# A change to a kernel

A Trainium2 kernel in raw Bass. Each change is traced through the code before it is run; then its result is given, and at the end why.

## The inputs

From the reference program:

~~~python
kernel_name = 'mk_decoder_postln_d2_seqx_r8_b56c59'
~~~

The reference program's inputs, by name, type and shape:

~~~text
x: float32 [16, 64, 128]
ctx_1024: float32 [16, 64, 128]
mask_Bx1x1xS2_ik0: int32 [16, 1, 1, 64]
L0_attn_wq: float32 [128, 128]
L0_attn_bq: float32 [128]
L0_attn_wk: float32 [128, 128]
L0_attn_bk: float32 [128]
L0_attn_wv: float32 [128, 128]
L0_attn_bv: float32 [128]
L0_attn_wp: float32 [128, 128]
L0_attn_bp: float32 [128]
L0_xattn_Wq: float32 [128, 128]
L0_xattn_bq: float32 [128]
L0_xattn_Wk: float32 [128, 128]
L0_xattn_bk: float32 [128]
L0_xattn_Wv: float32 [128, 128]
L0_xattn_bv: float32 [128]
L0_xattn_Wo: float32 [128, 128]
L0_xattn_bo: float32 [128]
L0_ffn_gate_w: float32 [8, 128]
L0_ffn_wg: float32 [8, 512, 128]
L0_ffn_wu: float32 [8, 512, 128]
L0_ffn_wd: float32 [8, 128, 512]
L1_attn_W_qkv: float32 [128, 3072]
L1_attn_W_out: float32 [1024, 128]
L1_xattn_Wq: float32 [128, 128]
L1_xattn_Wk: float32 [128, 128]
L1_xattn_Wv: float32 [128, 128]
L1_xattn_Wo: float32 [128, 128]
L1_ffn_W_fc: float32 [512, 128]
L1_ffn_ln_w: float32 [512]
L1_ffn_ln_b: float32 [512]
L1_ffn_W_proj: float32 [128, 512]
~~~

## The kernel

This version passes the check below. Parts that the changes do not touch are left out, as marked.

~~~python
from contextlib import ExitStack
import numpy as np
import concourse.bass as bass
from concourse import mybir
F32 = mybir.dt.float32
BF16 = mybir.dt.bfloat16
F32R = mybir.dt.float32r
I32 = mybir.dt.int32
U32 = mybir.dt.uint32
ALU = mybir.AluOpType
ACT = mybir.ActivationFunctionType
AX = mybir.AxisListType
P = 128
BATCH, SEQ = 16, 64
NT = BATCH * SEQ // P
HEADS = 16
DH = 8
DW = 64
PAIRS = HEADS // 2
EXPERTS, INNER = 8, 512
CH = INNER // P
BANK = 512
LN_EPS = 1e-5
C_ID, C_COS, C_SIN, C_HEAD, C_CAUSAL, C_IOTA, C_FILL0, C_FILL1, C_ONES, C_HALF, C_END = (
    0, 128, 192, 256, 264, 328, 336, 464, 592, 720, 722)
CAUSAL_FILL = -(2.0 ** 100)
def bf16_parts(value):
    parts, rest = [], np.float32(value)
    for _ in range(3):
        bits = np.array(rest, np.float32).view(np.uint32)
        part = np.array(bits & np.uint32(0xFFFF0000), np.uint32).view(np.float32)
        parts.append(float(part))
        rest = np.float32(rest - part)
    assert float(rest) == 0.0
    return parts
# ... lines 36 to 53 left out
def decoder_kernel(nc, A, out):
    with ExitStack() as ctx:
        def sb(name, shape, dt=F32):
            return ctx.enter_context(nc.sbuf_tensor(name, shape, dt))
        def sem(name):
            return ctx.enter_context(nc.semaphore(name))
        running = {}
        class Mark:
            def __init__(self, name, total=0):
                if name not in running:
                    running[name] = [sem(name), 0]
                self.sem, self.base = running[name]
                running[name][1] += total
            def at(self, n):
                return self.sem, self.base + n
        def bc(ap, axis, n):
            shape = list(ap.shape)
            shape.insert(axis, n)
            return ap.unsqueeze(axis).to_broadcast(shape)
        table = nc.inline_tensor(constants(), "shape_constants").ap()
        PS = ctx.enter_context(nc.psum_tensor("banks", [P, 8, BANK], F32))
        B_S, B_PT, B_Y, B_OX, B_K, B_Q = 0, 2, 4, 5, 6, 7
        cst = sb("cst", [P, C_END])
        X = sb("X", [P, NT, P])
        XR = sb("XR", [P, NT, P])
        XT = sb("XT", [P, NT * P])
        CT = sb("CT", [P, NT * P])
        WT = sb("WT", [P, 12, P])
        PR = sb("PR", [P, 2, HEADS * SEQ])
        PT = sb("PT", [P, 2, PAIRS, P])
        WQKV = sb("WQKV", [P, 3 * HEADS * DW])
        WOUT = sb("WOUT", [P, PAIRS, P])
        FCW = sb("FCW", [P, 2, CH, P])
        FCT = sb("FCT", [P, 2, CH, P])
# ... lines 88 to 98 left out
        QS = sb("QS", [P, 3, 2, P])
        TMP = sb("TMP", [P, 2, 4, SEQ])
        TC = sb("TC", [P, 2, 4, SEQ])
        TS = sb("TS", [P, 2, 4, SEQ])
        KT = sb("KT", [P, 2, 2, SEQ])
        KB = sb("KB", [P, 2, 2, 8, SEQ])
        VB = sb("VB", [P, 3, PAIRS, 2, 2, DH + 1])
# ... lines 106 to 109 left out
        R = sb("R", [P, 2, P])
# ... lines 111 to 127 left out
        U = sb("U", [P, 10240])
        XS = sb("XS", [P, 2, NT * P], F32R)
        WS = sb("WS", [P, 2, 3, 2, BANK], F32R)
        HS = sb("HS", [P, 2, 2, CH, BANK], F32R)
        ident = cst[:, C_ID:C_ID + P]
        def region(start, size, pattern=None, **k):
            v = U[:, start:start + size]
            return v.rearrange(pattern, **k) if pattern else v
        RAWW = region(0, 1536, "p (w f) -> p w f", w=12)
        CTXR = region(1536, 1024, "p (t f) -> p t f", t=NT)
        mki = region(2560, 512).bitcast(I32).rearrange("p (t k) -> p t k", t=NT)
        mri = U[0:6, 3072:3584].bitcast(I32).rearrange("p (t k) -> p t k", t=NT)
        RAW = region(4096, 6144, "p (n w i) -> p n w i", n=4, w=3)
        SG = PR[:, 0, :].rearrange("p (k t) -> p k t", k=2)
        HF = PR[:, 1, :].rearrange("p (k t) -> p k t", k=2)
        YE = PT[:, 1].rearrange("p r q -> p (r q)")[:, 0:BANK]
        FA = PT[:, 0].rearrange("p (n c) q -> p n (c q)", n=2)
        QK = region(0, 4096, "p (n c u t) -> p n c u t", n=2, c=2, u=PAIRS)
        VW = region(4096, 6144, "p (n b u a d) -> p n b u a d", n=3, b=2, u=PAIRS, a=2)
        YW = [XR, WT[:, 0:PAIRS, :]]
        FH = region(0, 1024, "p (n i) -> p n i", n=2)
        FN = region(1024, 1024, "p (n i) -> p n i", n=2)
        FT = region(2048, 1024, "p (n c t) -> p n c t", n=2, c=CH)
# ... lines 151 to 169 left out
        WNAMES = ["L0_attn_wq", "L0_attn_wk", "L0_attn_wv", "L0_attn_wp",
# ... lines 171 to 173 left out
        class Transposes:
            def __init__(self, name, groups, banks):
                self.groups, self.banks = groups, banks
                self.mm, self.copied = sem(name + "_transposed"), [sem(name + "_copied_act"), sem(name + "_copied_dve")]
            def pe(self, pe, some=None):
                for g in some or range(len(self.groups)):
                    waits, blocks, _ = self.groups[g]
                    for s, v in waits:
                        pe.wait_ge(s, v)
                    last = g - len(self.banks)
                    if last >= 0:
                        pe.wait_ge(self.copied[last % 2], last // 2 + 1)
                    bank = self.banks[g % len(self.banks)]
                    for n, (src, k) in enumerate(blocks):
                        m = pe.transpose(PS[:, bank, n * P:n * P + k], src, ident[0:k, 0:k])
                    m.then_inc(self.mm, 1)
            def copies(self, eng, part, some=None):
                for g in some or range(len(self.groups)):
                    if g % 2 != part:
                        continue
                    _, blocks, dst = self.groups[g]
                    eng.wait_ge(self.mm, g + 1)
                    src = PS[:, self.banks[g % len(self.banks)], 0:sum(k for _, k in blocks)]
                    if part == 0:
                        eng.activation(dst, src, ACT.Copy).then_inc(self.copied[0], 1)
                    else:
                        eng.tensor_copy(dst, src).then_inc(self.copied[1], 1)
            def done(self, eng, n=None):
                n = len(self.groups) if n is None else n
                eng.wait_ge(self.copied[0], (n + 1) // 2)
                if n > 1:
                    eng.wait_ge(self.copied[1], n // 2)
        def x_group(g):
            return ([(s_cst, 16), (s_x, 16)], [(X[:, 4 * g + j, :], P) for j in range(4)], XT[:, BANK * g:BANK * (g + 1)])
        def w_group(g):
            return ([(s_w, 16 * 9)] if g else [(s_w0, 16 * 4)], [(RAWW[:, 4 * g + j, :], P) for j in range(4)],
                    WT[:, 4 * g:4 * g + 4, :].rearrange("p w f -> p (w f)"))
        def c_group(g):
            return ([(s_ctx, 16)], [(CTXR[:, 4 * g + j, :], P) for j in range(4)], CT[:, BANK * g:BANK * (g + 1)])
        first = Transposes("first", [x_group(0), w_group(0), x_group(1)], [0, 1, 2])
        later = Transposes("later", [c_group(0), c_group(1), w_group(1), w_group(2),
                                      ([], [(gw[:, :], 8)], gwT[:, :])], [2, 3, 5])
        fct = Transposes("ternary", [([(s_tern, 1 + n)], [(FCW[:, n, c, :], P) for c in range(CH)],
                                      FCT[:, n, :, :].rearrange("p c f -> p (c f)")) for n in range(2)], [6, 7])
        class Norm:
            def __init__(self, name):
                self.r = Mark("residual_summed", 0 if name == "experts" else NT)
                self.st = Mark("stats_made", NT)
                self.mv = Mark("variance_made", NT)
                self.ve = Mark("eps_added", NT)
                self.rstd = Mark("rstd_made", NT)
                self.ln = Mark("normed", NT)
                self.xmm = Mark("x_transposed", NT)
                self.xev = Mark("xT_copied", NT)
                self.xr = Mark("bias_added", NT)
            def stats(self, dve, i, src):
                dve.bn_stats(stats[:, i % 2, :], src).then_inc(self.st.sem, 1)
                dve.wait_ge(*self.st.at(i + 1))
                dve.bn_aggr(mv[:, i % 2, :], stats[:, i % 2, :]).then_inc(self.mv.sem, 1)
            def rsqrt(self, pool, i):
                pool.wait_ge(*self.mv.at(i + 1))
                pool.tensor_scalar(ve[:, i % 2, :], mv[:, i % 2, 1:2], LN_EPS, None, ALU.add).then_inc(self.ve.sem, 1)
                pool.wait_ge(*self.ve.at(i + 1))
                pool.tensor_tensor(rstd[:, i % 2, :], ve[:, i % 2, :], half[:, :], ALU.pow).then_inc(self.rstd.sem, 1)
            def apply(self, dve, i, src):
                dve.wait_ge(*self.rstd.at(i + 1))
                dve.tensor_scalar(X[:, i, :], src, mv[:, i % 2, 0:1], rstd[:, i % 2, :],
                                  ALU.subtract, ALU.mult).then_inc(self.ln.sem, 1)
                dve.wait_ge(*self.ln.at(i + 1))
        class Stage:
            def none(self, eng, job):
                pass
# ... lines 246 to 250 left out
            def qkw_copies(self, eng, part, job):
                pass
# ... lines 253 to 263 left out
            def x_act(self, act, job):
                i = job.i
                act.wait_ge(*self.norm.xmm.at(i + 1))
                act.activation(XT[:, i * P:(i + 1) * P], PS[:, B_OX, 2 * P:3 * P], ACT.Copy).then_inc(self.norm.xev.sem, 1)
# ... lines 268 to 277 left out
            def ln_dve(self, dve, job):
                self.norm.apply(dve, job.i, R[:, job.i % 2, :])
            def rsqrt_pool(self, pool, job):
                self.norm.rsqrt(pool, job.i)
            def max_dve(self, dve, job):
                i, n = job.i, job.n
                dve.wait_ge(*self.s_mm.at(i + 1))
                s = PS[:, B_S:B_S + 2, :].rearrange("q g (h k) -> q (g h) k", k=SEQ)
                dve.tensor_reduce(mx[:, n % 2, :], s, AX.X, ALU.max).then_inc(self.max.sem, 1)
                dve.wait_ge(*self.max.at(i + 1))
                if job.ago(2):
                    dve.wait_ge(*job.ago(2).p_used())
# ... lines 290 to 297 left out
            def exp_act(self, act, job):
                act.wait_ge(*self.sub.at(job.i + 1))
                p = PR[:, job.n % 2, :]
                act.activation(p, p, ACT.Exp, scale=self.scale).then_inc(self.exp.sem, 1)
# ... lines 302 to 310 left out
            def pt_act(self, act, job):
                i, n = job.i, job.n
                if job.ago(2):
                    act.wait_ge(*job.ago(2).pt_used())
                for m in range(2):
                    act.wait_ge(*self.t_mm.at(2 * i + m + 1))
                    act.activation(PT[:, n % 2, 4 * m:4 * m + 4, :].rearrange("p r q -> p (r q)"),
                                   PS[:, B_PT + m, :], ACT.Copy).then_inc(self.pt.sem, 1)
            def p_used(self, i):
                return self.t_mm.at(2 * i + 2)
            def pt_read(self, i, m):
                return self.pt.at(2 * i + m + 1)
            def s_read(self, i):
                return self.sub.at(i + 1)
        class Narrow(Stage):
            def __init__(self, name, w, src, rope=False, bias=None, fill=None, row=None, next_row=None):
                self.w, self.src, self.rope, self.bias, self.fill = w, src, rope, bias, fill
                self.row, self.next_row, self.scale = row, next_row, float(DH) ** -0.5
                r = NT if rope else 0
                self.k_mm, self.q_mm, self.v_mm = Mark("k_projected", NT), Mark("q_projected", NT), Mark("v_projected", NT)
                self.tmpk, self.tmpq, self.cosd, self.shuf, self.sind = (
                    Mark("k_copied", r), Mark("q_copied", r), Mark("times_cos", r), Mark("pairs_swapped", r), Mark("times_sin", r))
                self.k_ready, self.q_ready, self.v_ready = Mark("k_ready", NT), Mark("q_ready", NT), Mark("v_ready", NT)
                self.kb, self.s_mm = Mark("k_blocks_made", 2 * NT), Mark("scored", NT)
                self.max, self.sub, self.exp = Mark("row_max_made", NT), Mark("max_subtracted", NT), Mark("exponentials_made", NT)
                self.t_mm, self.pt, self.pv = Mark("p_transposed", 2 * NT), Mark("pT_copied", 2 * NT), Mark("v_weighed", NT)
                self.rec, self.yn, self.y_mm = Mark("reciprocals_made", NT), Mark("y_normalized", NT), Mark("y_transposed", NT)
                self.yt, self.o_mm = Mark("yT_copied", NT), Mark("y_projected", NT)
                self.norm = Norm(name)
            def pt_used(self, i):
                return self.pv.at(i + 1)
            def y_read(self, i):
                return self.yn.at(i + 1)
            def qk_read(self, i):
                return [(self.tmpk if self.rope else self.k_ready).at(i + 1), (self.tmpq if self.rope else self.q_ready).at(i + 1)]
# ... lines 346 to 404 left out
            def v_read(self, i):
                return [self.v_ready.at(i + 1)]
            def y_pe(self, pe, job):
                i, n = job.i, job.n
                pe.wait_ge(*self.yn.at(i + 1))
                if job.ago(2):
                    pe.wait_ge(*job.ago(2).x_read())
                if job.before:
                    pe.wait_ge(*job.before.r_read())
                pe.transpose(PS[:, B_OX, 0:P], ysb[:, n % 2, :], ident).then_inc(self.y_mm.sem, 1)
            def o_pe(self, pe, job):
                pe.wait_ge(*self.yt.at(job.i + 1))
                pe.matmul(PS[:, B_OX, P:2 * P], yT[:, job.n % 2, :], WT[:, self.w + 3, :],
                          start=True, stop=True).then_inc(self.o_mm.sem, 1)
# ... lines 419 to 506 left out
            def kt_used(self, i):
                return self.kb.at(2 * i + 2)
# ... lines 509 to 524 left out
            def blocks_pool(self, pool, job):
                i, n = job.i, job.n
                pool.wait_ge(*self.k_ready.at(i + 1))
                if job.ago(2):
                    pool.wait_ge(*job.ago(2).kb_used())
                for g in range(2):
                    pool.tensor_tensor(KB[:, n % 2, g], bc(KT[:, n % 2, g, :], 1, 8),
                                       bc(cst[:, C_HEAD:C_HEAD + 8], 2, SEQ), ALU.mult).then_inc(self.kb.sem, 1)
            def kb_used(self, i):
                return self.s_mm.at(i + 1)
# ... lines 535 to 543 left out
            def bias_pool(self, pool, job):
                if self.next_row is not None:
                    i = job.i
                    if i == 0:
                        pool.wait_ge(s_b[1], 16 * NB)
                    pool.wait_ge(*self.norm.ln.at(i + 1))
                    pool.tensor_tensor(XR[:, i, :], X[:, i, :], rowb[:, self.next_row, :], ALU.add).then_inc(self.norm.xr.sem, 1)
        class Wide(Stage):
            wide = True
            def __init__(self, name):
                self.scale, self.row = float(DW) ** -0.5, None
                self.f_mm, self.f_act, self.f_dve = Mark("wide_projected"), Mark("wide_copied_act"), Mark("wide_copied_dve")
                self.s_mm = Mark("scored", NT)
                self.max, self.sub, self.exp = Mark("row_max_made", NT), Mark("max_subtracted", NT), Mark("exponentials_made", NT)
                self.sum, self.rec, self.pn = Mark("wide_summed", NT), Mark("reciprocals_made", NT), Mark("wide_p_normalized", NT)
                self.t_mm, self.pt, self.pv = Mark("p_transposed", 2 * NT), Mark("pT_copied", 2 * NT), Mark("v_weighed", 2 * NT)
                self.yt, self.o_mm = Mark("yT_copied", 2 * NT), Mark("y_projected", NT)
                self.norm = Norm(name)
            def pt_used(self, i):
                return self.pv.at(2 * i + 2)
            def y_read(self, i):
                return self.yt.at(2 * i + 2)
            def kt_used(self, i):
                return self.s_mm.at(i + 1)
            kb_used = kt_used
            def v_read(self, i):
                return self.fills_read(self.v_fill(i) + 1)
            def fills_read(self, f):
                return [self.f_act.at(f // 2 + 1), self.f_dve.at((f + 1) // 2)]
            def qk_read(self, i):
                return self.fills_read(self.qk_fill(i) + 3)
            def qk_fill(self, i):
                return 6 * i - 2 if i else 0
            def v_fill(self, i):
                return 6 * i + 8 if i < NT - 1 else 6 * NT - 2
            def fill(self, pe, f):
                if f >= 2:
                    pe.wait_ge(*self.fills_read(f - 2)[f % 2])
                return B_K + f % 2
# ... lines 583 to 640 left out
            def va_pe(self, pe, job):
                self.weigh(pe, job, 0)
            def vb_pe(self, pe, job):
                self.weigh(pe, job, 1)
# ... lines 645 to 655 left out
            def copy(self, eng, part, o, s):
                return eng.activation(o, s, ACT.Copy) if part == 0 else eng.tensor_copy(o, s)
# ... lines 658 to 677 left out
            def ya_act(self, act, job, m=0):
                i, n = job.i, job.n
                act.wait_ge(*self.pv.at(2 * i + m + 1))
                if i >= 2:
                    act.wait_ge(*self.o_mm.at(i - 1))
                act.activation(YW[n % 2][:, 4 * m:4 * m + 4, :].rearrange("p u q -> p (u q)"),
                               PS[:, B_Y, :], ACT.Copy).then_inc(self.yt.sem, 1)
            def yb_act(self, act, job):
                self.ya_act(act, job, 1)
# ... lines 687 to 695 left out
            def norm_pool(self, pool, job):
                i, n = job.i, job.n
                pool.wait_ge(*self.rec.at(i + 1))
                s = PR[:, n % 2, :].rearrange("q (h k) -> q h k", k=SEQ)
                pool.tensor_tensor(s, s, bc(rs[:, n % 2, :], 2, SEQ), ALU.mult).then_inc(self.pn.sem, 1)
        class Ternary(Stage):
            def __init__(self, name):
                self.row = None
                self.abs, self.gsum, self.thr, self.low = (
                    Mark("magnitudes_summed"), Mark("magnitude_totals_made"), Mark("thresholds_made"), Mark("negatives_found"))
                self.h_mm, self.gelu, self.st, self.mv = (
                    Mark("hidden_projected"), Mark("gelu_made"), Mark("hidden_stats_made"), Mark("hidden_variance_made"))
                self.ve, self.rstd, self.n = Mark("hidden_eps_added"), Mark("hidden_rstd_made"), Mark("hidden_normed")
                self.t_mm, self.ht, self.o_mm = Mark("hidden_transposed"), Mark("hiddenT_copied"), Mark("ternary_projected")
                self.norm = Norm(name)
            def s_read(self, i):
                return self.gelu.at(i + 1)
            def magnitudes(self, dve):
                dve.wait_ge(s_fc, 64)
                for n in range(2):
                    dve.tensor_reduce(gam[:, n:n + 1], FCW[:, n].rearrange("p c f -> p (c f)"), AX.X, ALU.add,
                                      apply_absolute_value=True).then_inc(self.abs.sem, 1)
            def totals(self, pe, bank_read):
                pe.wait_ge(*bank_read)
                pe.wait_ge(*self.abs.at(2))
                pe.matmul(PS[:, 6, 0:2], cst[:, C_ONES:C_ONES + P], gam[:, 0:2], start=True, stop=True)\
                    .then_inc(self.gsum.sem, 1)
# ... lines 723 to 746 left out
            def t_pe(self, pe, job):
                pass
            def pt_act(self, act, job):
                pass
            def max_dve(self, dve, job):
                pass
            def exp_act(self, act, job):
                i = job.i
                act.wait_ge(*self.h_mm.at(i + 1))
                if i >= 2:
                    act.wait_ge(*self.n.at(i - 1))
                act.activation(FH[:, i % 2, :], PS[:, B_S + i % 2, :], ACT.Gelu).then_inc(self.gelu.sem, 1)
            def sum_dve(self, dve, job):
                i = job.i
                dve.wait_ge(*self.gelu.at(i + 1))
                dve.bn_stats(hst[:, i % 2, 0:6], FH[:, i % 2, :]).then_inc(self.st.sem, 1)
                dve.wait_ge(*self.st.at(i + 1))
                dve.bn_aggr(hst[:, i % 2, 8:10], hst[:, i % 2, 0:6]).then_inc(self.mv.sem, 1)
            def hidden_pool(self, pool, job):
                i = job.i
                pool.wait_ge(*self.mv.at(i + 1))
                pool.tensor_scalar(hst[:, i % 2, 12:13], hst[:, i % 2, 9:10], LN_EPS, None, ALU.add).then_inc(self.ve.sem, 1)
                pool.wait_ge(*self.ve.at(i + 1))
                pool.tensor_tensor(hst[:, i % 2, 13:14], hst[:, i % 2, 12:13], half[:, :], ALU.pow).then_inc(self.rstd.sem, 1)
# ... lines 771 to 791 left out
                if i >= 2:
                    act.wait_ge(*self.o_mm.at(i - 1))
                for c in range(CH):
                    m = act.activation(FT[:, i % 2, c, :], PS[:, B_PT, P * c:P * (c + 1)], ACT.Identity,
                                       bias=lnwb[:, 1, c:c + 1], scale=lnwb[:, 0, c:c + 1])
                m.then_inc(self.ht.sem, 1)
            def o_pe(self, pe, job):
                i = job.i
                pe.wait_ge(*self.ht.at(i + 1))
                if job.before:
                    pe.wait_ge(*job.before.r_read())
                if job.ago(2) and job.ago(2).stage is not self:
                    pe.wait_ge(*job.ago(2).x_read())
                for c in range(CH):
                    m = pe.matmul(PS[:, B_OX, P:2 * P], FT[:, i % 2, c, :], FCT[:, 1, c, :], start=(c == 0), stop=(c == CH - 1))
                m.then_inc(self.o_mm.sem, 1)
            def x_pe(self, pe, job):
                pass
            def x_act(self, act, job):
                pass
        class Tile:
            def __init__(self, stage, i, n, stream):
                self.stage, self.i, self.n, self.stream = stage, i, n, stream
            def ago(self, k):
                return self.stream[self.n - k] if self.n >= k else None
            @property
            def before(self):
                return self.ago(1)
            @property
            def after(self):
                return self.stream[self.n + 1] if self.n + 1 < len(self.stream) else None
            @property
            def after2_any(self):
                return self.stream[self.n + 2] if self.n + 2 < len(self.stream) else None
            @property
            def after2(self):
                t = self.after2_any
                return t if t and not isinstance(t.stage, Ternary) and not t.stage.wide else None
            def p_used(self):
                return self.stage.p_used(self.i)
            def pt_used(self):
                return self.stage.pt_used(self.i)
            def pt_read(self, m):
                return self.stage.pt_read(self.i, m)
            def s_read(self):
                return self.stage.s_read(self.i)
            def y_read(self):
                return self.stage.y_read(self.i)
            def v_read(self):
                return self.stage.v_read(self.i)
            def kt_used(self):
                return self.stage.kt_used(self.i)
            def kb_used(self):
                return self.stage.kb_used(self.i)
            def x_read(self):
                return self.stage.norm.xev.at(self.i + 1)
            def r_read(self):
                return self.stage.norm.r.at(self.i + 1)
        def stream_of(*stages):
            tiles = []
            for st in stages:
                for i in range(NT):
                    tiles.append(Tile(st, i, len(tiles), tiles))
            return tiles
        DEPTH = 6
        def at(tiles, j):
            return tiles[j] if 0 <= j < len(tiles) else None
        def stream_pe(pe, tiles, extra):
            for j in range(len(tiles) + DEPTH):
                a = at(tiles, j - 2)
                if a:
                    a.stage.s_pe(pe, a)
                y = at(tiles, j - 5)
                if y:
                    y.stage.y_pe(pe, y)
                b = at(tiles, j - 1)
                if b:
                    b.stage.qkw_pe(pe, b)
                b = at(tiles, j)
                if b:
                    b.stage.qk_pe(pe, b)
                if a:
                    a.stage.v_pe(pe, a)
                extra(pe, j, False)
                t = at(tiles, j - 3)
                if t:
                    t.stage.t_pe(pe, t)
                v = at(tiles, j - 4)
                if v and (v.stage.wide or (y and y.stage.wide)):
                    v.stage.va_pe(pe, v)
                if y:
                    y.stage.o_pe(pe, y)
                if v and not (v.stage.wide or (y and y.stage.wide)):
                    v.stage.va_pe(pe, v)
                if v:
                    v.stage.vb_pe(pe, v)
                x = at(tiles, j - 6)
                if x:
                    x.stage.x_pe(pe, x)
                extra(pe, j, True)
        def stream_act(act, tiles, extra):
            for j in range(len(tiles) + DEPTH):
                y = at(tiles, j - 5)
                if y:
                    y.stage.y_act(act, y)
                b, q, v = at(tiles, j), at(tiles, j - 1), at(tiles, j - 2)
                if q:
                    q.stage.qkw_copies(act, 0, q)
                if b:
                    b.stage.qk_act(act, b)
                if v:
                    v.stage.vw_copies(act, 0, v)
                    v.stage.v_act(act, v)
                extra(act, j, False)
                t = at(tiles, j - 3)
                if t:
                    t.stage.pt_act(act, t)
                w = at(tiles, j - 4)
                if w:
                    w.stage.ya_act(act, w)
                if v:
                    v.stage.exp_act(act, v)
                if w:
                    w.stage.yb_act(act, w)
                x = at(tiles, j - 6)
                if x:
                    x.stage.x_act(act, x)
                extra(act, j, True)
        def stream_dve(dve, tiles, extra):
            for j in range(len(tiles) + DEPTH):
                y = at(tiles, j - 5)
                if y:
                    y.stage.y_dve(dve, y)
                x = at(tiles, j - 6)
                if x:
                    x.stage.ln_dve(dve, x)
                t = at(tiles, j - 3)
                if t:
                    t.stage.sum_dve(dve, t)
                v = at(tiles, j - 2)
                if v:
                    v.stage.max_dve(dve, v)
                if t and isinstance(t.stage, Ternary):
                    t.stage.hidden_dve(dve, t)
                b, q = at(tiles, j), at(tiles, j - 1)
                if q:
                    q.stage.qkw_copies(dve, 1, q)
                early = v and v.stage.wide
                if b and early:
                    b.stage.qk_dve(dve, b)
                if v:
                    v.stage.vw_copies(dve, 1, v)
                extra(dve, j, False)
                if y:
                    y.stage.r_dve(dve, y)
                if b and not early:
                    b.stage.qk_dve(dve, b)
                extra(dve, j, True)
        def stream_pool(pool, tiles):
            for j in range(len(tiles) + DEPTH):
                b = at(tiles, j - 1)
                if b:
                    b.stage.blocks_pool(pool, b)
                b = at(tiles, j)
                if b:
                    b.stage.cos_pool(pool, b)
                t = at(tiles, j - 3)
                if t:
                    t.stage.norm_pool(pool, t)
                    t.stage.hidden_pool(pool, t)
                y = at(tiles, j - 5)
                if y:
                    y.stage.rsqrt_pool(pool, y)
                x = at(tiles, j - 6)
                if x:
                    x.stage.bias_pool(pool, x)
        def nothing(eng, j, late):
            pass
        ROUNDS = [(0, 0), (1, 0), (0, 1), (1, 1)] + [(e, h) for e in range(2, EXPERTS) for h in range(2)]
        STEPS = 4 * len(ROUNDS)
        LAST = STEPS + 6
        def down_step(m):
            return m + 7 - min(4, max(0, (m - 8) // 12))
        def turn_step(k):
            return down_step(4 * k + 3) + 2
        class Experts:
            def __init__(self, prev):
                self.prev = prev
                self.gate_mm, self.gate_read = Mark("logits_made"), Mark("logits_copied")
                self.top, self.topi = Mark("logits_sorted"), Mark("experts_ranked")
                self.diff, self.e2, self.den = Mark("logit_difference_made"), Mark("second_exponential_made"), Mark("pair_sum_made")
                self.p1, self.p2, self.oh, self.comb = (
                    Mark("first_weight_made"), Mark("second_weight_made"), Mark("choices_made"), Mark("expert_weights_made"))
                self.g_mm, self.u_mm, self.silu, self.mul = (
                    Mark("gates_projected"), Mark("ups_projected"), Mark("silu_made"), Mark("hidden_made"))
                self.d_mm, self.acc = Mark("downs_projected"), Mark("expert_added")
                self.w_mm, self.w_hi, self.w_lo = (
                    Mark("expert_weights_transposed"), Mark("weights_high_made"), Mark("weights_low_made"))
                self.x_hi, self.x_lo = Mark("x_high_made"), Mark("x_low_made")
                self.h_hi, self.h_lo = Mark("hidden_high_made"), Mark("hidden_low_made")
                self.y_cp, self.y_mm = Mark("expert_output_copied"), Mark("expert_output_transposed")
                self.norm = Norm("experts")
            PARTS = ((0, 0), (0, 1), (1, 0))
            def weights_free(self, eng, g):
                e, w = g // 3, g % 3
                if e >= 2:
                    steps = 4 * (ROUNDS.index((e - 2, 1)) + 1)
                    eng.wait_ge(*(self.g_mm, self.u_mm, self.d_mm)[w].at(steps))
            def weights_pe(self, pe, g):
                e = g // 3
                if g % 3 == 0:
                    pe.wait_ge(s_raw[e % 4], 48 * (e // 4 + 1))
                if g >= 2:
                    pe.wait_ge(*self.w_lo.at(g - 1))
                for c in range(CH):
                    m = pe.transpose(PS[:, 6 + g % 2, P * c:P * (c + 1)], RAW[:, e % 4, g % 3, P * c:P * (c + 1)], ident)
                m.then_inc(self.w_mm.sem, 1)
            def weights_act(self, act, g):
                act.wait_ge(*self.w_mm.at(g + 1))
                self.weights_free(act, g)
                act.activation(WS[:, g // 3 % 2, g % 3, 0, :], PS[:, 6 + g % 2, :], ACT.Copy).then_inc(self.w_hi.sem, 1)
            def weights_dve(self, dve, g):
                dve.wait_ge(*self.w_hi.at(g + 1))
                w = WS[:, g // 3 % 2, g % 3]
                dve.tensor_tensor(w[:, 1, :], PS[:, 6 + g % 2, :], w[:, 0, :], ALU.subtract).then_inc(self.w_lo.sem, 1)
            def later_weights(self, n):
                for e in range(2, EXPERTS):
                    steps = 4 * (ROUNDS.index((e - 2, 1)) + 1)
                    if n == steps + (4 if e == 3 else 1):
                        return [3 * e, 3 * e + 1]
                    if n == down_step(steps - 1) + 1:
                        return [3 * e + 2]
                return []
            def gate_up(self, pe, n):
                k, c = n // 4, n % 4
                e, h = ROUNDS[k]
                if c == 0:
                    pe.wait_ge(*self.w_lo.at(3 * e + 2))
                    pe.wait_ge(*self.x_lo.at(h + 1))
                if n >= 2:
                    pe.wait_ge(*self.silu.at(n - 1))
                    pe.wait_ge(*self.mul.at(n - 1))
                for bank, w, s in ((n % 2, 0, self.g_mm), (2 + n % 2, 1, self.u_mm)):
                    for q, (a, b) in enumerate(self.PARTS):
                        m = pe.matmul(PS[:, bank, :], WS[:, e % 2, w, a, P * c:P * (c + 1)], XS[:, b, BANK * h:BANK * (h + 1)],
                                      start=(q == 0), stop=(q == 2))
                    m.then_inc(s.sem, 1)
            def down(self, pe, m):
                k, c = m // 4, m % 4
                pe.wait_ge(*self.h_lo.at(m + 1))
                if c == 0:
                    pe.wait_ge(*self.w_lo.at(3 * ROUNDS[k][0] + 3))
                if c == 0 and k >= 2:
                    pe.wait_ge(*self.acc.at(4 * (k - 1)))
                for q, (a, b) in enumerate(self.PARTS):
                    t = pe.matmul(PS[:, 4 + k % 2, :], WS[:, ROUNDS[k][0] % 2, 2, a, P * c:P * (c + 1)], HS[:, k % 2, b, c, :],
                                  start=(c == 0 and q == 0), stop=(c == CH - 1 and q == 2))
                t.then_inc(self.d_mm.sem, 1)
            def turn_pe(self, pe, k):
                pe.wait_ge(*self.y_cp.at(k + 1))
                for t in range(4):
                    m = pe.transpose(PS[:, 4 + k % 2, P * t:P * (t + 1)], YE[:, P * t:P * (t + 1)], ident)
                m.then_inc(self.y_mm.sem, 1)
            def turn_act(self, act, k):
                act.wait_ge(*self.d_mm.at(4 * k + 4))
                if k >= 1:
                    act.wait_ge(*self.y_mm.at(k))
                act.activation(YE, PS[:, 4 + k % 2, :], ACT.Copy).then_inc(self.y_cp.sem, 1)
            def step_pe(self, pe, n):
                if n == 0:
                    last = pre[-1]
                    pe.wait_ge(*last.s_read())
                    pe.wait_ge(*last.pt_read(1))
                if n < STEPS:
                    self.gate_up(pe, n)
                for m in range(STEPS):
                    if down_step(m) == n:
                        self.down(pe, m)
                for k in range(len(ROUNDS)):
                    if turn_step(k) == n:
                        self.turn_pe(pe, k)
                for g in self.later_weights(n):
                    if g == 6:
                        pe.wait_ge(*self.gate_read.at(1))
                    self.weights_pe(pe, g)
                if n == 60:
                    fc.totals(pe, self.w_lo.at(3 * EXPERTS))
            def step_act(self, act, n):
                if n < STEPS:
                    act.wait_ge(*self.g_mm.at(n + 1))
                    if n >= 2:
                        act.wait_ge(*self.mul.at(n - 1))
                    act.activation(SG[:, n % 2, :], PS[:, n % 2, :], ACT.Silu).then_inc(self.silu.sem, 1)
                if 1 <= n <= STEPS:
                    self.hidden_high(act, n - 1)
                for k in range(len(ROUNDS)):
                    if turn_step(k) == n + 1:
                        self.turn_act(act, k)
                for g in self.later_weights(n):
                    self.weights_act(act, g)
                if n == 9:
                    act.wait_ge(*self.diff.at(1))
                    act.activation(pk[:, 1, :], pk[:, 0, :], ACT.Exp).then_inc(self.e2.sem, 1)
            def step_dve(self, dve, n):
                if n < STEPS:
                    dve.wait_ge(*self.silu.at(n + 1))
                    dve.wait_ge(*self.u_mm.at(n + 1))
                    if n >= 2:
                        dve.wait_ge(*self.h_lo.at(n - 1))
                    dve.tensor_tensor(HF[:, n % 2, :], PS[:, 2 + n % 2, :], SG[:, n % 2, :], ALU.mult).then_inc(self.mul.sem, 1)
                if 1 <= n <= STEPS:
                    self.hidden_low(dve, n - 1)
                for g in self.later_weights(n):
                    self.weights_dve(dve, g)
                for k in range(len(ROUNDS)):
                    if turn_step(k) == n - 1:
                        self.accumulate(dve, k)
                if n == STEPS + 2:
                    self.norms(dve, 0)
                if n == 10:
                    self.route(dve)
                if n == 50:
                    fc.magnitudes(dve)
                if n == 62:
                    fc.quantize(dve)
            def x_high(self, act, h):
                act.wait_ge(*self.prev.xev.at(4 * h + 4))
                act.activation(XS[:, 0, BANK * h:BANK * (h + 1)], XT[:, BANK * h:BANK * (h + 1)], ACT.Copy)\
                   .then_inc(self.x_hi.sem, 1)
            def x_low(self, dve, h):
                dve.wait_ge(*self.x_hi.at(h + 1))
                x = slice(BANK * h, BANK * (h + 1))
                dve.tensor_tensor(XS[:, 1, x], XT[:, x], XS[:, 0, x], ALU.subtract).then_inc(self.x_lo.sem, 1)
            def pe(self, pe):
                pe.wait_ge(*self.prev.xev.at(NT))
                pe.wait_ge(*self.w_lo.at(6))
                for t in range(NT):
                    m = pe.matmul(PS[:, 6, 8 * t:8 * t + 8], XT[:, P * t:P * (t + 1)], gwT[:, :], start=True, stop=True)
                m.then_inc(self.gate_mm.sem, 1)
                for n in range(EARLY, LAST):
                    self.step_pe(pe, n)
                fct.pe(pe)
                for i in range(NT):
                    pe.wait_ge(*self.norm.ln.at(i + 1))
                    if i >= 2:
                        pe.wait_ge(*self.norm.xev.at(i - 1))
                    pe.transpose(PS[:, i % 2, 0:P], X[:, i, :], ident).then_inc(self.norm.xmm.sem, 1)
                pe.wait_ge(*self.norm.xev.at(NT))
            def hidden_high(self, act, n):
                k, c = n // 4, n % 4
                act.wait_ge(*self.mul.at(n + 1))
                if k >= 2:
                    act.wait_ge(*self.d_mm.at(n - 7))
                act.activation(HS[:, k % 2, 0, c, :], HF[:, n % 2, :], ACT.Copy).then_inc(self.h_hi.sem, 1)
            def hidden_low(self, dve, n):
                k, c = n // 4, n % 4
                dve.wait_ge(*self.h_hi.at(n + 1))
                dve.tensor_tensor(HS[:, k % 2, 1, c, :], HF[:, n % 2, :], HS[:, k % 2, 0, c, :], ALU.subtract)\
                   .then_inc(self.h_lo.sem, 1)
            def act(self, act):
                self.x_high(act, 1)
                for n in range(EARLY, LAST):
                    self.step_act(act, n)
                fct.copies(act, 0)
                for i in range(NT):
                    act.wait_ge(*self.norm.xmm.at(i + 1))
                    act.activation(XT[:, i * P:(i + 1) * P], PS[:, i % 2, 0:P], ACT.Copy).then_inc(self.norm.xev.sem, 1)
            def largest(self, dve):
                dve.wait_ge(*self.gate_mm.at(1))
                dve.tensor_copy(lg[:, :, :].rearrange("p t e -> p (t e)"), PS[:, 6, 0:8 * NT]).then_inc(self.gate_read.sem, 1)
                dve.wait_ge(*self.gate_read.at(1))
                for t in range(NT):
                    dve.max(top[:, t, :], lg[:, t, :]).then_inc(self.top.sem, 1)
                dve.wait_ge(*self.top.at(NT))
                dve.tensor_tensor(pk[:, 0, :], top[:, :, 1], top[:, :, 0], ALU.subtract).then_inc(self.diff.sem, 1)
            def route(self, dve):
                for t in range(NT):
                    dve.max_index(topi[:, t, :], top[:, t, :], lg[:, t, :]).then_inc(self.topi.sem, 1)
                dve.wait_ge(*self.topi.at(NT))
                dve.tensor_copy(topf[:, :, :], topi[:, :, 0:2]).then_inc(self.topi.sem, 1)
                dve.wait_ge(*self.e2.at(1))
                dve.tensor_scalar(pk[:, 2, :], pk[:, 1, :], 1.0, None, ALU.add).then_inc(self.den.sem, 1)
                dve.wait_ge(*self.den.at(1))
                dve.reciprocal(pk[:, 2, :], pk[:, 2, :]).then_inc(self.p1.sem, 1)
                dve.wait_ge(*self.p1.at(1))
                dve.tensor_tensor(pk[:, 3, :], pk[:, 1, :], pk[:, 2, :], ALU.mult).then_inc(self.p2.sem, 1)
                dve.wait_ge(*self.p2.at(1))
                dve.wait_ge(*self.topi.at(NT + 1))
                for r in range(2):
                    dve.tensor_tensor(comb[:, r], bc(cst[:, C_IOTA:C_IOTA + 8], 1, NT), bc(topf[:, :, r], 2, 8),
                                      ALU.is_equal).then_inc(self.oh.sem, 1)
                dve.wait_ge(*self.oh.at(2))
                for r in range(2):
                    dve.tensor_tensor(comb[:, r], comb[:, r], bc(pk[:, 2 + r, :], 2, 8), ALU.mult).then_inc(self.oh.sem, 1)
                dve.wait_ge(*self.oh.at(4))
                dve.tensor_tensor(comb[:, 0], comb[:, 0], comb[:, 1], ALU.add).then_inc(self.comb.sem, 1)
                dve.wait_ge(*self.comb.at(1))
            def accumulate(self, dve, k):
                dve.wait_ge(*self.y_mm.at(k + 1))
                e, h = ROUNDS[k]
                if k >= 1:
                    dve.wait_ge(*self.acc.at(4 * k))
                for j in range(4):
                    t = 4 * h + j
                    dve.scalar_tensor_tensor(XR[:, t, :], PS[:, 4 + k % 2, P * j:P * (j + 1)], comb[:, 0, t, e:e + 1],
                                             (X if e == 0 else XR)[:, t, :], ALU.mult, ALU.add).then_inc(self.acc.sem, 1)
            def dve(self, dve):
                self.largest(dve)
                self.x_low(dve, 1)
                for n in range(EARLY, LAST):
                    self.step_dve(dve, n)
                fct.copies(dve, 1)
                self.norms(dve, 1)
            def norms(self, dve, h):
                norm = self.norm
                dve.wait_ge(*self.acc.at(4 * (len(ROUNDS) - 1 + h)))
                for i in range(4 * h, 4 * h + 4):
                    dve.bn_stats(st8[:, i, :], XR[:, i, :]).then_inc(norm.st.sem, 1)
                for i in range(4 * h, 4 * h + 4):
                    dve.wait_ge(*norm.st.at(i + 1))
                    dve.bn_aggr(mv8[:, i, :], st8[:, i, :]).then_inc(norm.mv.sem, 1)
                dve.wait_ge(*norm.rstd.at(4 * h + 4))
                for i in range(4 * h, 4 * h + 4):
                    dve.tensor_scalar(X[:, i, :], XR[:, i, :], mv8[:, i, 0:1], rstd8[:, i, :],
                                      ALU.subtract, ALU.mult).then_inc(norm.ln.sem, 1)
            def pool(self, pool):
                pool.wait_ge(*self.w_mm.at(3 * EXPERTS))
                pool.memset(VW, 0.0).then_inc(s_wz, 1)
                norm = self.norm
                for h in range(2):
                    t = slice(4 * h, 4 * h + 4)
                    pool.wait_ge(*norm.mv.at(4 * h + 4))
                    pool.tensor_scalar(ve8[:, t, :], mv8[:, t, 1:2], LN_EPS, None, ALU.add).then_inc(norm.ve.sem, 4)
                    pool.wait_ge(*norm.ve.at(4 * h + 4))
                    pool.tensor_tensor(rstd8[:, t, :], ve8[:, t, :], bc(half[:, :], 1, 4), ALU.pow).then_inc(norm.rstd.sem, 4)
        a0 = Narrow("self0", 0, XT, rope=True, bias=0, row=0, next_row=1)
        a0.res, a0.input = Mark("first_residual_made"), None
        a1 = Narrow("cross0", 4, CT, bias=1, fill=0, row=1)
        a1.res, a1.input = a0.norm.xr, a0.norm
        moe = Experts(a1.norm)
        wide = Wide("wide")
        wide.input = moe.norm
        a2 = Narrow("cross1", 8, CT, fill=1)
        a2.input = wide.norm
        fc = Ternary("ternary")
        fc.input = a2.norm
        pre, post = stream_of(a0, a1), stream_of(wide, a2, fc)
        NB = 6
        DRAIN = len(pre)
        FIRST = {18: ([], [0]), 19: ([1], [2]), 20: ([3], [4]), 21: ([5], [6])}
        EARLY = 7
        def first_steps(j, late, prepare, step, eng):
            if j == 18 and not late:
                prepare(eng, 0)
            if j in FIRST:
                for n in FIRST[j][late]:
                    step(eng, n)
        def pre_pe(pe, j, late):
            if j == 1 and not late:
                later.pe(pe)
            if j == DRAIN and not late:
                for s in pre[-1].stage.qk_read(NT - 1):
                    pe.wait_ge(*s)
            if not late and j - DRAIN in (0, 1, 2):
                for g in (2 * (j - DRAIN), 2 * (j - DRAIN) + 1):
                    moe.weights_pe(pe, g)
            first_steps(j, late, lambda pe, h: None, moe.step_pe, pe)
        def pre_act(act, j, late):
            if j == 1 and not late:
                later.copies(act, 0)
            if not late and j - DRAIN in (0, 1, 2):
                for g in (2 * (j - DRAIN), 2 * (j - DRAIN) + 1):
                    moe.weights_act(act, g)
            first_steps(j, late, moe.x_high, moe.step_act, act)
        def masks(dve):
            dve.wait_ge(s_m, 16 * 5)
            dve.tensor_scalar(mk[:, :, :], mki[:, :, :], 0.0, 1.0, ALU.is_equal, ALU.subtract).then_inc(s_mk0, 1)
            dve.wait_ge(s_mk0, 1)
            dve.tensor_scalar(mk[:, :, :], mk[:, :, :], -1.0, None, ALU.mult).then_inc(s_mk0, 1)
            dve.tensor_scalar(mrb[:, :, :], mri[:, :, :], 0.0, None, ALU.is_equal).then_inc(s_mk, 1)
            dve.wait_ge(s_mk0, 2)
        def pre_dve(dve, j, late):
            if j == 1 and not late:
                later.copies(dve, 1)
            if j == 2 and not late:
                masks(dve)
            if not late and j - DRAIN in (0, 1, 2):
                for g in (2 * (j - DRAIN), 2 * (j - DRAIN) + 1):
                    moe.weights_dve(dve, g)
            first_steps(j, late, moe.x_low, moe.step_dve, dve)
        def load_biases(eng, b):
            w, o = (("L0_attn_b", "p"), ("L0_xattn_b", "o"))[b]
            for n, x in enumerate("qk"):
                for r in range(2):
                    eng.dma_start(qkb[64 * r:64 * r + 64, b, n, :], A[w + x].rearrange("(g p) -> p g", g=2),
                                  allow_slow_non_contiguous=True).then_inc(s_b[b], 16)
            eng.dma_start(bvc[:, b:b + 1], A[w + "v"].rearrange("(p o) -> p o", o=1)).then_inc(s_b[b], 16)
            eng.dma_start(rowb[:, b, :], A[w + o].partition_broadcast(P)).then_inc(s_b[b], 16)
        @block.sync
        def _(sp):
            def load(dst, src, s, **k):
                sp.dma_start(dst, src, **k).then_inc(s, 16)
            load(X[:, :, :], A["x"].rearrange("(t b) s f -> (b s) t f", b=2), s_x)
            for n in range(4):
                load(RAWW[:, n, :], A[WNAMES[n]], s_w0)
            load(CTXR[:, :, :], A["ctx_1024"].rearrange("(t b) s f -> (b s) t f", b=2), s_ctx)
            for n in range(4, 12):
                load(RAWW[:, n, :], A[WNAMES[n]], s_w)
            load(gw[:, :], A["L0_ffn_gate_w"], s_w)
            load_biases(sp, 1)
            mask = A["mask_Bx1x1xS2_ik0"].rearrange("(t b) x y k -> b (x y) t k", b=2)
            for b in range(2):
                load(mki[64 * b:64 * b + 64, :, :], mask[b].to_broadcast([64, NT, SEQ]), s_m)
            for j in range(3):
                load(mri[2 * j:2 * j + 2, :, :], mask[:, 0], s_m)
            def load_expert(e):
                for w, name in enumerate(("L0_ffn_wg", "L0_ffn_wu")):
                    load(RAW[:, e % 4, w].rearrange("p (c h) -> p c h", c=CH),
                         A[name][e].rearrange("(c i) h -> i c h", c=CH), s_raw[e % 4])
                load(RAW[:, e % 4, 2], A["L0_ffn_wd"][e], s_raw[e % 4])
            for e in range(4):
                load_expert(e)
            load(WQKV[:, :], A["L1_attn_W_qkv"], s_wide)
            load(WOUT[:, :, :], A["L1_attn_W_out"].rearrange("(u p) f -> p u f", p=P), s_wide)
            load(FCW[:, 0], A["L1_ffn_W_fc"].rearrange("(c i) f -> i c f", c=CH), s_fc)
            load(FCW[:, 1].rearrange("p c f -> p (c f)"), A["L1_ffn_W_proj"], s_fc)
            for n, name in enumerate(("L1_ffn_ln_w", "L1_ffn_ln_b")):
                load(lnwb[:, n, :], A[name].rearrange("(c p) -> p c", c=CH), s_fc, allow_slow_non_contiguous=True)
            for e in range(4, EXPERTS):
                sp.wait_ge(*moe.w_mm.at(3 * (e - 3)))
                load_expert(e)
            out_v = out.rearrange("(t b) s f -> (b s) t f", b=2)
            for i in range(NT):
                sp.wait_ge(*fc.norm.ln.at(i + 1))
                sp.dma_start(out_v[:, i, :], X[:, i, :]).then_inc(s_out, 16)
            sp.wait_ge(s_out, 16 * NT)
        @block.gpsimd
        def _(pool):
            pool.memset(half[:, :], -0.5).then_inc(s_half, 1)
            pool.memset(QS[:, :, :, :], 0.0).then_inc(s_z, 1)
            pool.memset(VB[:, :, :, :, :, :], 0.0).then_inc(s_z, 1)
            pool.wait_ge(s_cst, 16)
            pool.wait_ge(s_z, 2)
            for b in range(2):
                for a in range(2):
                    pool.tensor_copy(VB[:, :, :, b, a, DH], bc(cst[:, C_HALF + a:C_HALF + a + 1], 1, 3).to_broadcast([P, 3, PAIRS]))\
                        .then_inc(s_z, 1)
            pool.wait_ge(s_half, 1)
            pool.wait_ge(s_x, 16)
            pool.wait_ge(s_b[0], 16 * NB)
            stream_pool(pool, pre)
            moe.pool(pool)
            stream_pool(pool, post)
        @block.scalar
        def _(act):
            act.dma_start(cst[:, :], table).then_inc(s_cst, 16)
            load_biases(act, 0)
            first.copies(act, 0)
            act.wait_ge(s_b[0], 16 * NB)
            stream_act(act, pre, pre_act)
            moe.act(act)
            act.wait_ge(s_fc, 64)
            stream_act(act, post, nothing)
        @block.vector
        def _(dve):
            dve.wait_ge(s_cst, 16)
            dve.tensor_copy(idb[:, :], ident).then_inc(s_bf, 1)
            dve.tensor_copy(caus[:, :], cst[:, C_CAUSAL:C_CAUSAL + SEQ]).then_inc(s_bf, 1)
            dve.wait_ge(s_bf, 2)
            dve.tensor_copy(fills[:, :, :], cst[0:6, C_FILL0:C_FILL0 + 2 * P].rearrange("p (l q) -> p l q", l=2))\
               .then_inc(s_bfc, 1)
            first.copies(dve, 1)
            stream_dve(dve, pre, pre_dve)
            moe.dve(dve)
            stream_dve(dve, post, nothing)
        @block.tensor
        def _(pe):
            first.pe(pe)
            first.done(pe)
            pe.wait_ge(s_bfc, 1)
            stream_pe(pe, pre, pre_pe)
            moe.pe(pe)
            stream_pe(pe, post, nothing)
def kernel(**inputs):
    import concourse.bacc as _bacc
    from concourse.bass_utils import run_bass_kernel_spmd as _run
    nc = _bacc.Bacc("TRN2", target_bir_lowering=False, num_devices=1)
    arrays, args = {}, {}
    for name in inputs:
        a = np.ascontiguousarray(inputs[name])
        arrays[f"in_{name}_dram"] = a
        args[name] = nc.dram_tensor(f"in_{name}_dram", a.shape, mybir.dt.from_np(a.dtype), kind="ExternalInput").ap()
    out = nc.dram_tensor("out_0_dram", (BATCH, SEQ, P), F32, kind="ExternalOutput").ap()
    decoder_kernel(nc, args, out)
    r = _run(nc, [arrays], core_ids=[0])
    return r.results[0]["out_0_dram"]
~~~

## The check

Each version is built for the chip and then run in the instruction-level simulator with its race detector on. The run must end, and the outputs must be finite and agree with the reference within bounds. A version can fail by a data race, a semaphore race, a deadlock, NaN or inf, wrong values, a read of memory that it has not written, or a refusal by the build. The simulator fills memory that was never written with NaN and refuses most reads of bytes that still belong to an earlier tile.

## Change 1, to the kernel above

~~~diff
--- before.py
+++ after.py
@@ -969,11 +969,11 @@
             pass
         ROUNDS = [(0, 0), (1, 0), (0, 1), (1, 1)] + [(e, h) for e in range(2, EXPERTS) for h in range(2)]
         STEPS = 4 * len(ROUNDS)
-        LAST = STEPS + 6
         def down_step(m):
-            return m + 7 - min(4, max(0, (m - 8) // 12))
+            return m + 7 - min(2, max(0, (m - 8) // 12))
         def turn_step(k):
             return down_step(4 * k + 3) + 2
+        LAST = turn_step(len(ROUNDS) - 1) + 2
         class Experts:
             def __init__(self, prev):
                 self.prev = prev
@@ -1106,8 +1106,8 @@
                 for k in range(len(ROUNDS)):
                     if turn_step(k) == n - 1:
                         self.accumulate(dve, k)
-                if n == STEPS + 2:
-                    self.norms(dve, 0)
+                if n == turn_step(len(ROUNDS) - 2) + 2:
+                    self.statistics(dve, 0)
                 if n == 10:
                     self.route(dve)
                 if n == 50:
@@ -1200,9 +1200,11 @@
                 self.x_low(dve, 1)
                 for n in range(EARLY, LAST):
                     self.step_dve(dve, n)
+                self.statistics(dve, 1)
+                self.apply(dve, 0)
+                self.apply(dve, 1)
                 fct.copies(dve, 1)
-                self.norms(dve, 1)
-            def norms(self, dve, h):
+            def statistics(self, dve, h):
                 norm = self.norm
                 dve.wait_ge(*self.acc.at(4 * (len(ROUNDS) - 1 + h)))
                 for i in range(4 * h, 4 * h + 4):
@@ -1210,6 +1212,8 @@
                 for i in range(4 * h, 4 * h + 4):
                     dve.wait_ge(*norm.st.at(i + 1))
                     dve.bn_aggr(mv8[:, i, :], st8[:, i, :]).then_inc(norm.mv.sem, 1)
+            def apply(self, dve, h):
+                norm = self.norm
                 dve.wait_ge(*norm.rstd.at(4 * h + 4))
                 for i in range(4 * h, 4 * h + 4):
                     dve.tensor_scalar(X[:, i, :], XR[:, i, :], mv8[:, i, 0:1], rstd8[:, i, :],
~~~

### Trace

1. The diff, hunk by hunk.
   - `down_step`: the cap on the shift goes from 4 to 2. This touches the PE steps of `down`, `turn_step`, `later_weights`, banks 4 and 5, `HS` and `YE`.
   - `LAST`: 70 becomes `turn_step(15) + 2`.
   - `step_dve`: `norms(dve, 0)` at step 66 becomes `statistics(dve, 0)` at `turn_step(14) + 2`.
   - `Experts.dve`: the tail was `fct.copies(dve, 1)` then `norms(dve, 1)`. It becomes `statistics(1)`, `apply(0)`, `apply(1)`, `fct.copies(dve, 1)`. This touches `X`, `mv8`, `rstd8`, `FCT`, bank 7 and the semaphores `st`, `mv`, `rstd`, `ln` and ternary's `copied[1]`.
   - `norms` is split into `statistics` and `apply`.

2. Step numbers. `ROUNDS` has 4 + 12 = 16 entries and `STEPS` = 64. New `down_step`: m = 0 gives 7, m = 19 gives 26, m = 20 gives 26, m = 31 gives 37, m = 32 gives 37, m = 63 gives 68. `turn_step(15)` = 70, so `LAST` = 72. The last `turn_act` is at n = 69, `turn_pe` at 70 and `accumulate(15)` at 71. All lie inside `range(7, 72)`. `down_step(0)` = 7 = `EARLY`, so no down falls in the prelude steps.

3. Are weights still loaded in order and before use? Experts 2 to 7 have `steps` = 12, 16, 24, 32, 40, 48. Groups: 6,7 at 13; 8 at 19; 9,10 at 20; 11 at 23; 12,13 at 25; 14 at 30; 15,16 at 33; 17 at 38; 18,19 at 41; 20 at 45; 21,22 at 49; 23 at `down_step(47)+1` = 53 (52 before). The order of g is kept. Group 23 is needed by `down(56)` at step 61, and group 22 by `gate_up(56)`. `fc.totals` at 60 waits `self.w_lo.at(3 * EXPERTS)`, which step 53 supplies. No cycle here.

4. Do the later downs starve `HS`? `hidden_high(n)` runs in ACT step n+1 and waits `self.d_mm.at(n - 7)`, the down of chunk n-8. With the largest shift of 7 that down is in PE step n-1, and from m = 32 it is in step n-3. `gate_up(n)` waits only for silu and mul of chunk n-2. The pipeline advances.

5. Banks 4 and 5. `down` for round k waits `self.acc.at(4 * (k - 1))`, which is round k-2. Let D = `down_step(4(k-2)+3)`; then `turn_pe` is at D+2, `accumulate` at D+3, and the next start in that bank at D+4 or D+5. For k = 15, round 13 has D = 60, accumulation at 63, and `down(60)` is at step 65. `YE` is guarded by `act.wait_ge(*self.y_mm.at(k))`. These close.

6. Statistics for half 0. `turn_step(14)` = `down_step(59) + 2` = 66, so they run at n = 68, and `accumulate(14)` ran at 67. The wait is `acc.at(60)`, reached. Half 1 waits `acc.at(64)`, supplied at n = 71. `mv8`, `st8` and `rstd8` are written in disjoint slices 0:4 and 4:8, so letting statistics 1 run ahead of `rstd` for half 0 overwrites nothing.

7. Can running ahead upset the semaphore counts? `mv` may go from base+4 to base+8 before the pool passes `norm.mv.at(4)`. All increments come from DVE, which is strict FIFO, and the fourth one belongs to half 0. The pool adds 4 to `rstd` for half 0 before it adds 4 for half 1. `apply(0)` waits base+4 and `apply(1)` base+8; both waits carry the `mv` order through the pool. The operands of `apply` are the former ones.

8. Does the new tail deadlock? PE runs `fct.pe(pe)` for groups 0 and 1. Both have `last < 0`, so no copied wait is taken. PE then waits `ln`. DVE's `apply` needs only the pool, whose waits are `w_mm.at(24)` and `mv`. DVE then reaches `eng.wait_ge(self.mm, g + 1)` = 2, already given. No cycle appears.

9. What did the moved `fct.copies(dve, 1)` protect? Group 1 is transposed into bank 7 (`[6, 7]`, g = 1), and DVE reads it with `eng.tensor_copy(dst, src)`. Formerly DVE issued this copy before `norms(dve, 1)`, so `ln` 5 to 8 came after it. PE ends `moe.pe` with `pe.wait_ge(*self.norm.xev.at(NT))`; `xev(8)` needs `xmm(8)`, which needs `ln(8)`. The Trainium skill's tensor engine page gives DVE a strict FIFO queue, so the old `ln(8)` put PE after the read of bank 7. Now `ln(8)` is incremented by `apply(1)`, and the copy follows it. `xev(8)` no longer implies the read.

10. Who next writes bank 7? The post stream begins with wide job 0, `qk_fill(0)` = 0, and `qk_read` names fill 3, so job 0's fills include 0 to 3. `fill` is:
    `if f >= 2: pe.wait_ge(*self.fills_read(f - 2)[f % 2])`
    `return B_K + f % 2`
    Fill 0 goes to bank 6 without a wait, and fill 1 goes to bank 7 without a wait. Bank 6 is safe: ACT's `fct.copies(act, 0)` precedes its eight XT copies, so `xev(8)` covers it. Bank 7 has no such cover. DVE's fct copy and PE's fill 1 both follow `ln(8)`, one directly and one through PE transpose, ACT copy and `xev`, with nothing printed between the two.

11. Could another wait order them? `fct.done(pe)` would, yet no printed PE line before the first fill has it; `moe.pe` is printed whole. The body of wide's `qkw_pe` is left out, so a wait there cannot be excluded. Fill 2 is the first printed wait on a fill copy and fill 3 the first on DVE's, both after fill 1. The wait on fill 1's own copy by DVE runs the other way. Timing usually favours the copy, but ordering is what counts: the PSUM page of the Trainium skill says a TensorE write against a VectorE read of one bank and quadrant collides and must be guarded by a semaphore per bank.

12. What of the data in `FCT[:, 1]`? `o_pe` of the ternary stage reads it much later, after `job.before.r_read()`, which DVE increments in the post stream behind the copy. That read is ordered by the DVE queue. `quantize` is left out; its step 62 and the `s_tern` waits did not move.

13. Weighing. The schedule arithmetic, weights, accumulation banks, half-wise statistics and counts hold. The one fault found is the lost order between DVE's read of bank 7 in `fct.copies(dve, 1)` and PE's unguarded fill 1 of wide. It is an unordered pair on every schedule unless the unseen `qkw_pe` waits. The forecast is a data race on PSUM bank 7.

Verdict before the run: it fails with a data race (chance of passing: 21 in 100).

### Result

The version failed with a data race.

~~~text
PsumBankConflict: PSUM bank conflict (core 0): PE WRITE(banks) and the earlier DVE READ(banks) both use PSUM bank 7, partitions 0-31, and nothing orders them: the earlier instruction is DVE instruction #503 and engine PE is only synchronized with DVE instructions through #502.
Prior Instruction I-2971 : DVE TensorCopy wait:S[ternary_transposed]>=2 out=[dt.float32@FCT_set+512:[[1024, 128], [1, 512]]] in=[dt.float32@banks_set+3584:[[4096, 128], [1, 512]]]  update:S[ternary_copied_dve]++1
Current Instruction I-5563 :  PE Matmult out=[dt.float32@banks_set+3584:[[4096, 128], [1, 128]]] in=[dt.float32@XT_set:[[1024, 128], [1, 128]], dt.float32@WQKV_set+1536:[[3072, 128], [3, 128]]] start_tensor_calc=True stop_tensor_calc=True tile_size=(128, 128) tile_position=(0, 0) 
~~~

## Trying a fix

Steps 9 and 10 found it. DVE #503 (I-2971) is the bank 7 copy and PE I-5563 is `fill` 1; #502 is the last `apply(1)`. PE needs a wait on `ternary_copied_dve`; `fct.done(pe)` at the end of `moe.pe` supplies it and keeps the new order.

~~~diff
--- before.py
+++ after.py
@@ -1138,4 +1138,5 @@
                     pe.transpose(PS[:, i % 2, 0:P], X[:, i, :], ident).then_inc(self.norm.xmm.sem, 1)
                 pe.wait_ge(*self.norm.xev.at(NT))
+                fct.done(pe)
             def hidden_high(self, act, n):
                 k, c = n // 4, n % 4
~~~

`fct.done(pe)` waits for 1 on each copied semaphore, and each is incremented exactly once, so PE passes only after both copies. The DVE copy needs only `ternary_transposed` at 2, given before PE's X transposes, so no cycle arises. The remaining risk is a second conflict in the post stream, hidden so far by this one; the printed bank and buffer orders show none. Chance of passing: 90 in 100.

The patched version passed the check.

The run confirms that the one added line removes the conflict and uncovers no second fault; the patched version was not run on a chip. The patch cures the fault. Its wait on ACT's copy adds nothing, since `xev` 8 already covers it. What it gives up is any overlap of fill 0 in bank 6 with DVE's copy. Placing `fct.copies(dve, 1)` before `self.apply(dve, 1)` would also serve by the printed order; this was not run. That I-5563 is fill 1 rests partly on the left-out `qkw_pe`.

## Why change 1 failed

The deciding rule, that two engines sharing a PSUM bank and quadrant need a semaphore between them, is in both the message and the Trainium skill's PSUM page. Before the change the copy preceded `ln` 5 to 8 on DVE, so PE's last `xev` wait covered it. By that page an overlap on a chip raises `PSUM_COLLISION` and gives a mostly wrong read. Whether the two overlap in time there was not run; nothing prevents it.

The trace in hindsight. Steps 9 and 10 decided it, and their numbers hold when recounted. Step 4 says too much with "only": where `c == 0`, `gate_up` also waits for `self.w_lo.at(3 * e + 2)` and `self.x_lo.at(h + 1)`; this does not touch the forecast. Step 8's list of the pool's waits leaves out those on `norm.ve`, which the pool itself supplies, so its finding of no cycle stands. The left-out body of `qkw_pe` was the open doubt in step 11; the message settles it, since it shows no wait that carried PE past the copy. Step 11's remark that timing usually favours the copy was a guess and was not run. The patched version keeps the new step schedule, the split statistics and the DVE order, which agrees with the conclusions of steps 2 to 8.

To carry over. When a PSUM access is moved behind the last increment that another engine waits for, find that engine's next access to the same bank and quadrant, and check that some chain of waits still reaches past the moved access.
